# A change to a kernel

A Trainium2 kernel in raw Bass. Each change is traced through the code before it is run; then its result is given, and at the end why.

## The inputs

From the reference program:

~~~python
kernel_name = 'mk_gnn_preln_d4_gnn_r32_810ac8'
~~~

The reference program's inputs, by name, type and shape:

~~~text
x: float32 [3125, 64]
src: int32 [103125]
dst: int32 [103125]
edge_attr_64: float32 [103125, 64]
edge_attr_8: float32 [103125, 8]
edge_weight: float32 [103125]
L0_gnn_W: float32 [64, 64]
L0_gnn_a: float32 [1, 128]
L0_gnn_ln_gamma: float32 [64]
L0_gnn_ln_beta: float32 [64]
L1_gnn_Wk1: float32 [64, 64]
L1_gnn_Wk2: float32 [64, 64]
L1_gnn_Wk3: float32 [64, 576]
L1_gnn_Wv1: float32 [64, 64]
L1_gnn_Wv2: float32 [64, 64]
L1_gnn_Wv3: float32 [64, 576]
L1_gnn_W_logit: float32 [128, 4]
L1_gnn_W_out: float32 [576, 64]
L2_gnn_W: float32 [64, 64]
L2_gnn_a_src: float32 [64]
L2_gnn_a_dst: float32 [64]
L2_gnn_b: float32 [64]
L3_gnn_attn_w: float32 [128]
~~~

## The kernel

This version passes the check below. Parts that the changes do not touch are left out, as marked.

~~~python
from contextlib import ExitStack, contextmanager
import concourse.bass as bass
from concourse import mybir
P = 128
N, D, E = 3125, 64, 103125
NB = -(-N // P)
NP = NB * P
W = 808
K = 4
T = W // K
TW = K * P
S = 8
CT = P // S
CN = -(-T // CT)
PAD_SRC, PAD_DST = NP, NP - 1
GE = 512
GN = P * W // GE
G1 = GN - P
KE = GE // P
WD = 20
# ... lines 21 to 26 stand in the diff
COLS = 512
NJ = -(-N // COLS)
CROW = 3126
# ... lines 30 to 36 left out
C_ID, C_SEL, C_NID = 0, P, P + 4 * P
# ... lines 38 to 40 left out
C_GROUP = C_ALL + COLS
# ... lines 42 to 44 left out
        self.eng, self.sem, self.n, self.var = eng, sem, 0, None
# ... lines 46 to 54 left out
    def do(self, ins):
        self.ran(ins)
        self.settle()
# ... lines 58 to 65 left out
def build(nc, x_in, src_in, dst_in, dst_before, dst_after, ea64, ea8, ew, w0, a0, gam, bet, wk1, wk2, wk3, wv1, wv2, wv3,
          wlog, wout, w2, a2s, a2d, b2, aw3, const, out):
    F32, BF16, F16, I32 = mybir.dt.float32, mybir.dt.bfloat16, mybir.dt.float16, mybir.dt.int32
    ALU, ACT, AX = mybir.AluOpType, mybir.ActivationFunctionType, mybir.AxisListType.X
# ... lines 70 to 83 left out
    with ExitStack() as ctx:
        def sb(name, shape, dt=F32):
            return ctx.enter_context(nc.sbuf_tensor(name, shape, dt))
        def sem(name):
            return ctx.enter_context(nc.semaphore(name))
        cst = sb("cst", [P, C_ALL])
        ident = cst[:, C_ID:C_ID + P]
# ... lines 91 to 94 left out
        eps = sb("eps", [P, 1])
# ... lines 96 to 101 left out
        exist = sb("exist", [P, NB])
        first_end = sb("first_end", [P, 1], I32)
        end_i = sb("end_i", [P, NB], I32)
# ... lines 105 to 110 left out
        feat, score_of, other_of = proj[:, :, 2:D + 2], proj[:, :, 0], proj[:, :, 1]
        main = sb("main", [D, 3, D + 2])
        vrep = sb("vrep", [D, P])
        stat = sb("stat", [P, 4, NB])
        gamb = sb("gamb", [P, D])
        betb = sb("betb", [P, D])
        b2b = sb("b2b", [P, D])
# ... lines 118 to 174 left out
        ht = big_m[0:D, :]
# ... lines 176 to 184 left out
        tmp_n = sb("tmp_n", [P, NB, D])
        agg = sb("agg", [P, NB, D + 1])
# ... lines 187 to 236 left out
        got = c3(NB * D).rearrange("p (b f) -> p b f", b=NB)
# ... lines 238 to 244 left out
        banks = ctx.enter_context(nc.psum_tensor("banks", [P, 8 * COLS], F32))
        ps = [banks[:, i * COLS:(i + 1) * COLS] for i in range(8)]
        phase = sem("phase")
        pe_go, pool_go, dve_go = sem("pe_go"), sem("pool_go"), sem("dve_go")
        dve_steps = sem("dve_steps")
# ... lines 250 to 265 left out
        ln_var, ln_std, h_ready = sem("ln_var"), sem("ln_std"), sem("h_ready")
        ht_ps, ht_sb = sem("ht_ps"), sem("ht_sb")
# ... lines 268 to 275 left out
        arg_ready, exp_ready, p_ready, pv_done = (
            sem("arg_ready"), sem("exp_ready"), sem("p_ready"), sem("pv_done"))
        mt_ps, mt_sb, stat_sb, mrow_ps, mrow_sb = (
            sem("mt_ps"), sem("mt_sb"), sem("stat_sb"), sem("mrow_ps"), sem("mrow_sb"))
        ot_sb, agg_ps = sem("ot_sb"), sem("agg_ps")
        act_q, act_a = sem("act_q"), sem("act_a")
# ... lines 282 to 302 left out
            sem("tv_ps"), sem("y_ps"), sem("dt_sb"), sem("vt_sb"), sem("msg_ps"), sem("msg_sb"),
            sem("msgx_ps"), sem("run_sb"))
# ... lines 305 to 311 stand in the diff
            eng.wait_ge(phase, 5 * k)
        def at(sem_, value, eng):
# ... lines 314 to 318 left out
        def each(first, last, body):
            for b in range(first, last):
                body(b, b % 4, b // 4, b // 2)
        @block.sync
        def _(sp):
            sp.dma_start(walkc, const[:, C_ALL:C_END]).then_inc(walk_in, 16)
            for tile, rows in ((dgi, dst_in), (sgi, src_in)):
                rows = rows.rearrange("p w -> (p w)").rearrange("(g n) -> g n", n=GE)
                sp.dma_start(tile[:, 0, :], rows[0:P, :]).then_inc(walk_in, 16)
                sp.dma_start(tile[0:G1, 1, :], rows[P:GN, :]).then_inc(walk_in, 16)
            rows = dst_before.rearrange("p w -> (p w)").rearrange("(g n) -> g n", n=GE)
            with nc.allow_non_contiguous_dma(reason="one number of each group"):
                sp.dma_start(last_dst[:, 0:1], rows[0:P, 0:1]).then_inc(walk_in, 16)
                sp.dma_start(last_dst[0:G1, 1:2], rows[P:GN, 0:1]).then_inc(walk_in, 16)
# ... lines 333 to 349 left out
            for dest, row in ((gamb, gam), (betb, bet), (b2b, b2)):
                sp.dma_start(dest[:, :], row.rearrange("(o d) -> o d", o=1).to_broadcast([P, D])).then_inc(wloaded, 16)
# ... lines 352 to 438 left out
            def p1_load(t, par):
                sp.dma_start(eat[par], ea64[bass.ds(t, 1), :, :].rearrange("o p f -> (o p) f")).then_inc(ea_in[par], 16)
            def p1_first(t, par):
                sp.dma_start(first[par], placed_v[:, bass.ds(t * (K * D), K * D)]).then_inc(first_in[par], 16)
# ... lines 443 to 445 left out
            def p1_rows(t, par, n):
                sp.wait_ge(gathered[par], n)
                sp.dma_start(xs_dump[:, bass.ds(t * (K * D), K * D)], xs[par]).then_inc(xs_out[par], 16)
            def p1_value(t, par):
                sp.wait_ge(h2v_sb, t + 1)
                sp.dma_start(hs_dump[bass.ds(t, 1), :, :].rearrange("o d n -> (o d) n"), h2v[par][0:D, :]).then_inc(hs_out[par], 16)
            full = K * 16
            def p1_turn(t, par, n, more=True):
# ... lines 454 to 461 left out
                    p1_components(t, par)
                if t:
# ... lines 464 to 470 stand in the diff
            for par in range(2):
                p1_components(par, par)
# ... lines 473 to 489 left out
            barrier(sp, 2)
            sp.dma_start(wedge, ew).then_inc(split_in, 16)
            barrier(sp, 3)
            sp.wait_ge(setup_p, 2)
            def p2_rows(t, par):
                sp.dma_start(xs2[par], xs_dump[:, bass.ds(t * (K * D), K * D)]).then_inc(tile_in[par], 16)
            def p2_hidden(t, par):
                for k in range(2):
                    sp.dma_start(hv[par][k * D:(k + 1) * D, :], hs_dump[bass.ds(t, 1), :, :].rearrange("o p f -> (o p) f")).then_inc(hidden_in[par], 16)
                    sp.dma_start(sht2[par][D * k:D * k + 3 * S, :], sh_rows[1, t // CT, :, t % CT * TW:(t % CT + 1) * TW]).then_inc(hidden_in[par], 16)
            def p2_store(t, par):
                sp.wait_ge(run_sb, t + 1)
                sp.dma_start(run_v[:, bass.ds(t * (K * D), K * D)], run[par]).then_inc(run_out[par], 16)
# ... lines 503 to 515 left out
                p2_store(t, t % 2)
            for par in range(2):
                sp.wait_ge(run_out[par], 16 * (T // 2))
# ... lines 519 to 527 stand in the diff
            sp.wait_ge(x_out, 32)
        @block.gpsimd
        def _(pool):
# ... lines 531 to 534 left out
            for i in range(-(-WN // WIDE)):
                if i >= 2:
                    pool.wait_ge(relaid_sb, 2 * i - 2)
                for w in range(i * WIDE, min(i * WIDE + WIDE, WN)):
                    pool.indirect_dma_start(out=win[i % 2][:, (w % WIDE) * BW:(w % WIDE + 1) * BW], out_offset=None, in_=slots,
                                            in_offset=bass.IndirectOffsetOnAxis(ap=slot_i[:, w:w + 1], axis=0)).then_inc(win_in[i % 2], 16)
                if i == 1:
                    pool.wait_ge(rows_ready, 1)
                for b in range(3 * i - 3, min(3 * i, NB)) if i else ():
                    if b >= 3:
                        pool.wait_ge(row_counted, b - 2)
                    pool.indirect_dma_start(out=found[b % 3], out_offset=None, in_=dst_in,
                                            in_offset=bass.IndirectOffsetOnAxis(ap=row_i[:, b:b + 1], axis=0)).then_inc(row_found[b % 3], 16)
            barrier(pool, 1)
            pool.wait_ge(p_ready, NB)
            pool.wait_ge(agg_ps, 4)
# ... lines 551 to 558 stand in the diff
            pool.indirect_dma_start(out=seed[:, :], out_offset=None, in_=h_table,
                                    in_offset=bass.IndirectOffsetOnAxis(ap=dsti[:, 0:1], axis=0)).then_inc(seed_in, 16)
            def p1_gather(t, par, n):
# ... lines 562 to 567 left out
                for k in range(K):
                    pool.indirect_dma_start(out=xs[par][:, k * D:(k + 1) * D], out_offset=None, in_=h_table,
                                            in_offset=bass.IndirectOffsetOnAxis(ap=gidx[par][:, k:k + 1], axis=0)).then_inc(gathered[par], 16)
# ... lines 571 to 575 left out
            barrier(pool, 2)
            barrier(pool, 3)
# ... lines 578 to 594 left out
            def p2_xa(t, par):
                pool.wait_ge(tile_in[par], (t // 2 + 1) * 16)
                at(xa_ps, t - 1, pool)
                ac = logit[:, bass.ds(t * K, K), :]
                o = xa[par].rearrange("p (c f) -> p c f", c=K)
                i0 = xs2[par].rearrange("p (c f) -> p c f", c=K)
                for hd, (lo, hi) in enumerate(HEADS):
                    pool.tensor_tensor(o[:, :, lo:hi], i0[:, :, lo:hi], ac[:, :, hd:hd + 1].to_broadcast([P, K, hi - lo]), ALU.mult)
                pool.tensor_tensor(x0[par].rearrange("p (c f) -> p c f", c=K), i0, ac[:, :, 0:1].to_broadcast([P, K, D]), ALU.mult).then_inc(xa_sb, 1)
# ... lines 604 to 608 left out
            barrier(pool, 4)
            pool.wait_ge(chain_d, 14)
            pool.indirect_dma_start(out=run_rows, out_offset=bass.IndirectOffsetOnAxis(ap=first_end[:, 0:1], axis=0),
                                    in_=carryc[:, :], in_offset=None, compute_op=ALU.add, oob_is_err=True).then_inc(carry_out, 16)
# ... lines 613 to 622 stand in the diff
            def over_groups(dest, left, right):
                for h, n in enumerate((P, G1)):
                    last = pe.matmul(dest, left(h, n), right[h][0:n, :], start=h == 0, stop=h == 1)
                return last
# ... lines 627 to 639 left out
            def step(s, r):
# ... lines 641 to 645 left out
                for k in range(KE):
                    last = pe.matmul(ps[4 + r % 2][:, 0:BW], row_hot[r][:, k * P:(k + 1) * P], col_hot[r][:, k * BW:(k + 1) * BW],
                                     start=k == 0, stop=k == KE - 1)
                last.then_inc(counted_ps, 1)
# ... lines 650 to 659 left out
            for k in range(2):
                last = pe.transpose(ps[1 + k][0:D, 0:D], wtmp[:, k, :], ident[0:D, 0:D])
            last.then_inc(setup_a, 1)
            pe.wait_ge(setup_d, 5)
            pe.matmul(ps[3][0:D, 0:2], wtmp[:, 0, :], vtmp[:, 0, :], start=True, stop=True)
# ... lines 665 to 673 stand in the diff
                for b in range(NB):
                    last = pe.matmul(ps[b // 7][:, (b % 7) * (D + 2):(b % 7 + 1) * (D + 2)], ht[:, b * P:(b + 1) * P], main[:, k, :],
                                     start=True, stop=True)
                    if b % 7 == 6 or b == NB - 1:
                        last.then_inc(proj_ps, 1)
                for j in range(NJ) if k == 0 else ():
                    if j == 4:
                        pe.wait_ge(proj_sb, 4)
                    n = min(COLS, NP - j * COLS)
                    pe.matmul(ps[(4 + j) % 8][:, 0:n], vrep[:, :], ht[:, j * COLS:j * COLS + n], start=True, stop=True).then_inc(brow_ps, 1)
            def sums(base, rows):
                def body(b, par, i):
# ... lines 686 to 688 left out
                    for j in range(NJ):
                        n = min(COLS, N - j * COLS)
                        last = pe.matmul(ps[j][0:rows, 0:n], proj[:, b, 2:rows + 2] if base else lw[par][:, :], ptile[par][:, j * COLS:j * COLS + n],
                                         start=b == 0, stop=b == NB - 1)
                        if b == NB - 1 or j == NJ - 1:
                            last.then_inc(pv_done, 1)
# ... lines 695 to 700 left out
            def back(k, rows):
                for b in range(NB):
# ... lines 703 to 706 left out
                    last = pe.transpose(ps[b // 7][:, (b % 7) * rows:(b % 7 + 1) * rows], ot[0:rows, b * P:(b + 1) * P], ident[0:rows, 0:rows])
                    if b % 7 == 6 or b == NB - 1:
                        last.then_inc(agg_ps, 1)
# ... lines 710 to 723 left out
            def tb(t, j):
                rows = slice(D * (j % 2), D * (j % 2 + 1))
                pe.matmul(ps[5 + j % 2][:, :], sel[rows, j, :], sht[t % 2][rows, :], start=True, stop=True).then_inc(tb_ps, 1)
            def kmm(t, j):
                pe.wait_ge(bt_sb, t * 4 + j + 1)
                for k in range(2):
                    last = pe.matmul(ps[7][k * D:(k + 1) * D, 0:TW // 2], k3[j], bt[j][:, k * (TW // 2):(k + 1) * (TW // 2)], start=j == 0, stop=j == 3)
# ... lines 731 to 737 left out
            def p1_hidden(t):
# ... lines 739 to 742 left out
                for k in range(2):
                    last = pe.matmul(ps[1 + k][:, 0:TW // 2], w1[k * D:(k + 1) * D, :], eat[t % 2][k * D:(k + 1) * D, :], start=True, stop=True)
                last.then_inc(h1_ps, 1)
            def p1_logits(t):
                pe.wait_ge(prod_sb, t + 1)
                at(lg_sb, t // 4, pe)
                for g in range(2):
                    for o in range(2):
                        part = 2 * g + o
                        last = pe.matmul(ps[0][32 * part:32 * part + 32, 0:P], wl[:, t % 4, o, :], prod[t % 2][:, o * (TW // 2) + g * P:o * (TW // 2) + (g + 1) * P],
# ... lines 753 to 758 left out
            def p1_transpose(t):
                pe.wait_ge(u_ready, t + 1)
                at(ut_sb, t, pe)
                for g in range(2):
                    last = pe.transpose(ps[1][:, TW // 2 + g * P:TW // 2 + (g + 1) * P], u[t % 2][:, g * P:(g + 1) * P], ident)
# ... lines 764 to 808 left out
            def p2_basis(t, j):
                at(dt_sb, t * 4 if j < 2 else t * 4 + 2, pe)
                rows = slice(D * (j % 2), D * (j % 2 + 1))
                pe.matmul(ps[3 + j % 2][:, :], sel[rows, j, :], sht2[t % 2][rows, :], start=True, stop=True).then_inc(tv_ps, 1)
            def p2_value(t, j):
                at(vt_sb, t * 5 - 1 if j < 2 else t * 5 + 2, pe)
                rows = slice(j % 2 * D, (j % 2 + 1) * D)
                pe.matmul(ps[5 + j % 2][:, :], v3[j][rows, :], hv[t % 2][rows, :], start=True, stop=True).then_inc(y_ps, 1)
            def p2_own(t):
                at(vt_sb, t * 5, pe)
                for half in range(2):
                    last = pe.matmul(ps[1][half * D:(half + 1) * D, 0:TW // 2], v3[4][:, 0:D],
                                     hv[t % 2][:, half * (TW // 2):(half + 1) * (TW // 2)], start=True, stop=True)
                last.then_inc(y_ps, 1)
            def p2_message(j):
                for k in range(2):
                    if j < 4:
                        last = pe.matmul(ps[2][k * D:(k + 1) * D, 0:TW // 2], wo[j], vt[j][:, k * (TW // 2):(k + 1) * (TW // 2)], start=j == 0, stop=False)
                    else:
                        last = pe.matmul(ps[2][k * D:(k + 1) * D, 0:TW // 2], wo[4 + k], vt[4], start=False, stop=True)
                return last
            def p2_turned(t):
# ... lines 831 to 834 left out
                for g in range(2):
                    last = pe.transpose(ps[0][:, g * P:(g + 1) * P], xa[t % 2][:, g * P:(g + 1) * P], ident)
                last.then_inc(xa_ps, 1)
            def p2_back(t):
                pe.wait_ge(msg_sb, t + 1)
                at(msgr_sb, t, pe)
                for g in range(2):
                    last = pe.transpose(ps[7][:, g * P:(g + 1) * P], msgt[:, g * P:(g + 1) * P], ident)
# ... lines 843 to 870 left out
            barrier(pe, 4)
# ... lines 872 to 874 left out
            barrier(pe, 5)
            for k, layer in enumerate((2, 3)):
                node_stage(1 + k, layer)
                pe.wait_ge(maxed, NB * (k + 1))
                for b in range(NB):
                    last = pe.transpose(ps[b // 4][:, (b % 4) * P:(b % 4 + 1) * P], big_m[:, b * P:(b + 1) * P], ident)
                    if b % 4 == 3 or b == NB - 1:
                        last.then_inc(mt_ps, 1)
                pe.wait_ge(mt_sb, NJ * (k + 1))
                for i in range(2):
                    pe.wait_ge(stat_sb, 2 * k + i + 1)
                    for b in range(NB):
# ... lines 887 to 889 left out
                        last = pe.transpose(ps[bank % 8][:, (b % 4) * P:(b % 4 + 1) * P], stat[:, 2 + i, b:b + 1].to_broadcast([P, P]), ident)
                        if b % 4 == 3 or b == NB - 1:
                            last.then_inc(mrow_ps, 1)
# ... lines 893 to 909 stand in the diff
                    act.activation(brow[:, j * COLS:j * COLS + n], ps[(4 + j) % 8][:, 0:n], ACT.Copy).then_inc(brow_sb, 1)
            def evac(k, rows):
                for j in range(NJ):
                    n = min(COLS, N - j * COLS)
                    act.wait_ge(pv_done, PV * k + NB + j)
                    act.activation(ot[0:rows, j * COLS:j * COLS + n], ps[j][0:rows, 0:n], ACT.Copy).then_inc(ot_sb, 1)
            act.wait_ge(left_go, 1)
            def distance(s, r):
                at(left_ready, s - 3, act)
                for k in range(KE):
                    last = act.activation(apart[r % 4][:, k * P:(k + 1) * P], iota16[:, 0:P], ACT.Abs, bias=minus_key[:, k, bass.ds(s, 1)])
                last.then_inc(apart_sb, 1)
            def left(s, r):
                act.wait_ge(apart_sb, s + 1)
                at(counted_ps, s - 3, act)
                act.activation(row_hot[r], apart[r], ACT.Relu, bias=ones[:, 0:1], scale=-1.0).then_inc(left_ready, 1)
# ... lines 926 to 932 left out
                    left(i * 8 + (8 + j), j % 4)
            for s in range(SL - 8, SL):
# ... lines 935 to 941 stand in the diff
            def l0_mask(b, r, quarter, half):
                act.wait_ge(c4_in[r], quarter * 16 + 16)
# ... lines 944 to 946 left out
                act.activation(mask[r % 2], ctile4[r], ACT.Relu, bias=big[:, :], scale=-BIG).then_inc(masked, 1)
            def l0_score(b, r):
                act.wait_ge(bias_ready, b + 1)
                at(exp_ready, b - 1, act)
                act.activation(stile[r % 2], brow[:, 0:N], ACT.Identity, bias=mx[r][:, 0:1], scale=0.2).then_inc(scored, 1)
            def l0_exp(b, r):
                act.wait_ge(arg_ready, b + 1)
                at(pv_done, b - 1, act)
                act.activation(ptile[r % 2], stile[r % 2], ACT.Exp).then_inc(exp_ready, 1)
# ... lines 956 to 967 left out
            l0_exp(NB - 3, (NB - 3) % 4)
            l0_score(NB - 1, (NB - 1) % 4)
# ... lines 970 to 977 stand in the diff
                at(h2v_ps, t - 1, act)
                act.activation(h1[t % 2].rearrange("p (k n) -> p k n", k=2), banks[:, COLS:3 * COLS].rearrange("p (k n) -> p k n", k=2)[:, :, 0:TW // 2],
# ... lines 980 to 988 left out
            def keep_logits(t):
                act.wait_ge(lg_ps, t + 1)
                at(fold_ps, t // 4, act)
                act.activation(lgt, ps[0][:, 0:P], ACT.Copy).then_inc(lg_sb, 1)
            def keep_folded(k):
                n = min(4, T - 4 * k) * K
                act.wait_ge(fold_ps, k + 1)
                act.activation(logit[:, 4 * k * K:4 * k * K + n, :].rearrange("p c h -> p (c h)"), ps[2][:, TW // 2:TW // 2 + n * 4], ACT.Copy).then_inc(fold_sb, 1)
            def p1_turned(t, par):
                act.wait_ge(ut_ps, t + 1)
                at(prod_sb, t - 1, act)
                act.activation(ut[par], ps[1][:, TW // 2:TW], ACT.Copy).then_inc(ut_sb, 1)
# ... lines 1001 to 1013 left out
            barrier(act, 2)
            act.wait_ge(act_q, 1)
            act.activation(logit, logit, ACT.Exp).then_inc(act_a, 1)
            act.wait_ge(act_q, 2)
            act.activation(logit, logit, ACT.Sqrt).then_inc(act_a, 1)
            barrier(act, 3)
            def p2_message(t):
                act.wait_ge(msg_ps, t + 1)
                at(msgx_ps, t, act)
                act.activation(msgt, ps[2][:, 0:TW // 2], ACT.Copy).then_inc(msg_sb, 1)
            def p2_turned(t, r):
                act.wait_ge(xa_ps, t + 1)
                at(dt_sb, t * 4 - 8, act)
                for half in range(2):
                    for k in range(2):
                        copied = act.activation(xat[r][half * D:(half + 1) * D, k * (TW // 2):(k + 1) * (TW // 2)],
                                                ps[0][k * D:(k + 1) * D, 0:TW // 2], ACT.Copy)
                copied.then_inc(xat_sb, 1)
                at(vt_sb, t * 5 - 10, act)
                act.activation(x0t[r], ps[0][:, TW // 2:TW], ACT.Copy).then_inc(xat_sb, 1)
            def p2_back(t):
                act.wait_ge(msgx_ps, t + 1)
                at(run_sb, t, act)
                act.activation(msgr, ps[7][:, 0:TW // 2], ACT.Copy).then_inc(msgr_sb, 1)
            for t in range(-1, T + 2):
                if 0 <= t - 2:
                    p2_message(t - 2)
                if t + 1 < T:
                    p2_turned(t + 1, (t + 1) % 3)
# ... lines 1043 to 1051 stand in the diff
                    act.wait_ge(mrow_ps, 2 * NJ * k + j + 1)
                    act.activation(big_m[:, j * COLS:j * COLS + n], ps[j][:, 0:n], ACT.Copy).then_inc(mrow_sb, 1)
                def score(b, r):
                    act.activation(stile4[r], big_m[:, 0:N], ACT.Identity,
                                   bias=proj[:, b, 0:1]).then_inc(scored, 1)
                def exp(b, r):
                    act.wait_ge(arg_ready, b + (NB * (1 + k) + 1))
                    at(pv_done, b + (PV * (1 + k) - 1), act)
                    act.activation(ptile[r % 2], stile4[r], ACT.Exp).then_inc(exp_ready, 1)
# ... lines 1061 to 1069 left out
                score(3, 3)
                each(1, NB - 3, turn)
                for b in range(NB - 3, NB):
# ... lines 1073 to 1081 stand in the diff
            do, ran, settle = st.do, st.ran, st.settle
            V = nc.vector
            def signal(s_):
                dve.drain().then_inc(s_, 1)
            ran(V.memset(x[:, :, :], 0.0))
            signal(setup_d)
            ran(V.memset(zeros, 0.0))
            signal(setup_d)
# ... lines 1090 to 1092 left out
            halves = ((0, slice(0, P)), (1, slice(0, G1)))
# ... lines 1094 to 1180 left out
            ran(V.tensor_reduce(out=nfull[:, 1:2], in_=same_next[:, :], op=ALU.min, axis=AX))
            signal(setup_d)
# ... lines 1183 to 1186 left out
            do(V.tensor_tensor(c3_, frow.rearrange("p (o n) -> p o n", o=1).to_broadcast([P, NB, P]),
                               nid.rearrange("p (b o) -> p b o", o=1).to_broadcast([P, NB, P]), ALU.is_le))
            do(V.tensor_reduce(out=cnt, in_=c3_, op=ALU.add, axis=AX))
            do(V.tensor_scalar(row_f, cnt, -1.0, 0.0, ALU.add, ALU.max))
            do(V.tensor_copy(out=row_i[:, :], in_=row_f))
            signal(rows_ready)
# ... lines 1193 to 1196 left out
            ran(V.tensor_copy(out=main[:, 2, 2:D + 2], in_=ident[0:D, 0:D]))
            signal(setup_d)
            dve.wait_ge(setup_a, 3)
            ran(V.tensor_copy(out=main[:, 0, 0:2], in_=ps[3][0:D, 0:2]))
            ran(V.tensor_copy(out=main[:, 1, 0:2], in_=ps[4][0:D, 0:2]))
            settle()
# ... lines 1203 to 1229 stand in the diff
                dve.wait_ge(win_in[i % 2], 16 * (WIDE * (i // 2) + n))
                w4 = win[i % 2].rearrange("p (w b d) -> p b w d", w=WIDE, b=NB)
# ... lines 1232 to 1236 left out
                for b in range(3 * i - 3, min(3 * i, NB)) if i else ():
                    dve.wait_ge(row_found[b % 3], 16 * (b // 3 + 1))
                    at(row_counted, b, dve)
                    V.scalar_tensor_tensor(junk_b, found[b % 3], nid[:, b:b + 1], ones[:, 0:1].to_broadcast([P, W]),
# ... lines 1241 to 1245 left out
            signal(counted)
            dve.wait_ge(shifted, 1)
            do(V.tensor_tensor(exist[:, :], cnt, ps[3][:, 0:NB], ALU.subtract))
            do(V.tensor_scalar(exist[:, :], exist[:, :], 1.0, None, ALU.min))
# ... lines 1250 to 1256 left out
            barrier(dve, 1)
            def l0_top(b, r, between=None):
# ... lines 1259 to 1263 left out
                V.tensor_tensor_reduce(out=unused, in0=brow[:, 0:N], in1=mask[r % 2], scale=1.0, scalar=-3.0e38,
                                       op0=ALU.subtract, op1=ALU.max, accum_out=m[:, 0:1]).then_inc(row_maxed, 1)
# ... lines 1266 to 1271 left out
                V.scalar_tensor_tensor(m[:, 0:1], sc, 0.2, m[:, 2:3], ALU.mult, ALU.subtract).then_inc(bias_ready, 1)
# ... lines 1273 to 1275 left out
            def l0_back(b, r):
                at(pv_done, b - 1, dve)
# ... lines 1278 to 1282 left out
                do(V.reciprocal(out=m[:, 2:3], in_=m[:, 2:3]))
                V.tensor_scalar(lw[par][:, 0:D], feat[:, b, :], m[:, 2:3], None, ALU.mult).then_inc(p_ready, 1)
# ... lines 1285 to 1287 left out
            do(V.tensor_reduce(out=lowest[:, :], in_=brow[:, 0:N], op=ALU.min, axis=AX))
# ... lines 1289 to 1292 left out
            l0_turn(1, 1, 0, 0)
            each(2, NB - 2, l0_turn)
# ... lines 1295 to 1320 stand in the diff
                    dve.wait_ge(raw_in[r], 16 * (c // 2 + 1))
                    at(split_out[r], 16 * 6 * (c // 2), dve)
# ... lines 1323 to 1329 left out
                elif i % 4 == 2:
                    ran(V.tensor_tensor(v, v, high, ALU.subtract))
                elif i % 4 == 3:
                    ran(V.tensor_copy(out=mid, in_=v))
                elif i == 4:
                    ran(V.tensor_tensor(low, v, mid, ALU.subtract))
                else:
                    V.tensor_tensor(low, v, mid, ALU.subtract).then_inc(split_sb, 1)
# ... lines 1338 to 1459 left out
            V.tensor_tensor(logit, logit, seg, ALU.subtract).then_inc(act_q, 1)
            dve.wait_ge(act_a, 1)
# ... lines 1462 to 1466 left out
            V.tensor_scalar(logit, logit, 0.0, None, ALU.max).then_inc(act_q, 1)
            barrier(dve, 3)
# ... lines 1469 to 1488 left out
            barrier(dve, 4)
# ... lines 1490 to 1494 left out
            do(V.tensor_copy(out=gate_b[:, :], in_=ps[1][0:D, 0:P]))
            do(V.tensor_tensor_scan(chainr[:, 1:P + 1], gate_f[:, :], gate_b[:, :], 0.0, ALU.mult, ALU.add))
# ... lines 1497 to 1508 stand in the diff
                    dve.wait_ge(mask_in[r], quarter * 16 + (16 + (7 if r == 0 else 6) * 16 * k))
                    at(maxed, b + NB * k, dve)
                    if b == 0:
                        V.tensor_scalar(big_m[:, 0:N], mask4[r], proj[:, b, 0:1], -1.0, ALU.subtract, ALU.mult).then_inc(maxed, 1)
                    else:
                        V.scalar_tensor_tensor(big_m[:, 0:N], mask4[r], proj[:, b, 0:1], big_m[:, 0:N], ALU.subtract, ALU.max,
# ... lines 1515 to 1517 left out
                for j in range(NJ):
                    n = min(4, NB - 4 * j)
                    dve.wait_ge(mt_ps, NJ * k + j + 1)
                    V.tensor_reduce(out=mxt[:, 4 * j:4 * j + n], in_=ps[j][:, 0:n * P].rearrange("p (b n) -> p b n", b=n),
                                    op=ALU.max, axis=AX).then_inc(mt_sb, 1)
                dve.wait_ge(mt_sb, NJ * (k + 1))
                do(V.tensor_tensor(stat[:, 0, :], mxt[:, :], other_of, ALU.add))
                do(V.scalar_tensor_tensor(stat[:, 1, :], stat[:, 0, :], slope, stat[:, 0, :], ALU.mult, ALU.max))
                V.tensor_tensor(stat[:, 2, :], other_of, stat[:, 1, :], ALU.subtract).then_inc(stat_sb, 1)
                V.scalar_tensor_tensor(stat[:, 3, :], other_of, slope, stat[:, 1, :], ALU.mult, ALU.subtract).then_inc(stat_sb, 1)
                ran(V.tensor_scalar(slope_score[:, :], score_of, slope, None, ALU.mult))
                for j in range(NJ):
                    n = min(COLS, NP - j * COLS)
                    dve.wait_ge(mrow_ps, 2 * NJ * k + NJ + j + 1)
                    ran(V.tensor_copy(out=brow[:, j * COLS:j * COLS + n], in_=ps[(NJ + j) % 8][:, 0:n]))
                settle()
                def mid(b, r):
                    dve.wait_ge(scored, b + (NB * (1 + k) + 1))
                    V.scalar_tensor_tensor(stile4[r], brow[:, 0:N], slope_score[:, bass.ds(b, 1)], stile4[r], ALU.add, ALU.max).then_inc(arg_ready, 1)
                def rear(b, r, half):
# ... lines 1538 to 1540 left out
                    at(pv_done, b + (PV * (1 + k) - 1), dve)
# ... lines 1542 to 1545 left out
                mid(0, 0)
                mid(1, 1)
                each(0, NB - 2, turn)
# ... lines 1549 to 1572 stand in the diff
           "L1_gnn_W_logit", "L1_gnn_W_out", "L2_gnn_W", "L2_gnn_a_src", "L2_gnn_a_dst", "L2_gnn_b",
           "L3_gnn_attn_w", "const")
def kernel(**inputs):
# ... lines 1576 to 1578 left out
    def rows(a, fill, shape):
        a = np.asarray(a)
        full = np.full((P * W,) + a.shape[1:], fill, a.dtype)
        full[:E] = a
        return full.reshape(shape)
    arrays = {k: np.asarray(v) for k, v in inputs.items()}
    src, dst = (rows(arrays[k], f, (P * W,)) for k, f in (("src", PAD_SRC), ("dst", PAD_DST)))
    arrays["src"], arrays["dst"] = src.reshape(P, W), dst.reshape(P, W)
    arrays["dst_before"] = np.concatenate([np.full(1, -1, dst.dtype), dst[:-1]]).reshape(P, W)
    arrays["dst_after"] = np.concatenate([dst[1:], np.full(1, -1, dst.dtype)]).reshape(P, W)
    ea64 = rows(arrays["edge_attr_64"], 0, (P, T, K, D))[:, :, list(ORDER), :].reshape(P, T, 2, 2, D)
    arrays["edge_attr_64"] = ea64.transpose(1, 2, 4, 3, 0).reshape(T, P, TW // 2)
    ea8 = np.zeros((CN * CT, K, P, S), np.float32)
    ea8[:T] = rows(arrays["edge_attr_8"], 0, (P, T, K, S))[:, :, list(ORDER), :].transpose(1, 2, 0, 3)
# ... lines 1593 to 1602 left out
    for part in range(3):
# ... lines 1604 to 1624 left out
~~~

## The check

Each version is built for the chip and then run in the instruction-level simulator with its race detector on. The run must end, and the outputs must be finite and agree with the reference within bounds. A version can fail by a data race, a semaphore race, a deadlock, NaN or inf, wrong values, a read of memory that it has not written, or a refusal by the build. The simulator fills memory that was never written with NaN and refuses most reads of bytes that still belong to an earlier tile.

## Change 1, to the kernel above

~~~diff
--- before.py
+++ after.py
@@ -21,6 +21,7 @@
 WN = -(-N // WD)
 BW = NB * WD
 SL = 360
+HALVES = ((0, 14), (14, NB))
 PV = NB - 1 + -(-N // 512)
 WIDE = 16
 assert GN + WN - 1 <= SL and SL % 8 == 0
@@ -305,7 +306,7 @@
         half_ps = sem("half_ps")
         msgr_sb, pool_steps = sem("msgr_sb"), sem("pool_steps")
         run_out = [sem(f"run_out{i}") for i in range(2)]
-        carry_out, sums_in = sem("carry_out"), sem("sums_in")
+        carry_out, sums_in = sem("carry_out"), [sem(f"sums_in{i}") for i in range(2)]
         x_ready, x_out = sem("x_ready"), sem("x_out")
         def barrier(eng, k):
             eng.drain().then_inc(phase, 1)
@@ -464,7 +465,7 @@
                     p1_value(t - 1, 1 - par)
             for par in range(2):
                 p1_load(par, par)
-            sp.wait_ge(h_ready, 2)
+            sp.wait_ge(h_ready, 4)
             sp.dma_start(h_table[0:NP, :].rearrange("(b p) f -> p b f", p=P), h[:, :, :]).then_inc(table_out, 16)
             store_components(0)
             components_stored(0)
@@ -519,9 +520,11 @@
             barrier(sp, 4)
             barrier(sp, 5)
             for k, layer in enumerate((2, 3)):
+                if k:
+                    sp.wait_ge(pv_done, PV * 2)
                 load_pass(mask_rows, mask4, mask_in, maxed, NB * k)
                 load_pass(c_rows, ctile, c_in, p_ready, NB * (1 + k))
-                barrier(sp, 6 + k)
+            barrier(sp, 6)
             sp.wait_ge(x_ready, 1)
             sp.dma_start(out[0:(NB - 1) * P, :].rearrange("(b p) f -> p b f", p=P), x[:, 0:NB - 1, :]).then_inc(x_out, 16)
             sp.dma_start(out[(NB - 1) * P:N, :], x[0:N - (NB - 1) * P, NB - 1, :]).then_inc(x_out, 16)
@@ -551,8 +554,9 @@
             for v in (wb, wl, k3[4], wo[4], wo[5], sht[0], sht[1]):
                 z = pool.memset(v, 0.0)
             z.then_inc(setup_p, 1)
-            pool.wait_ge(h_ready, 2)
             for b in range(NB):
+                if b in (0, HALVES[1][0]):
+                    pool.wait_ge(h_ready, 3 if b == 0 else 4)
                 pool.indirect_dma_start(out=placed, out_offset=bass.IndirectOffsetOnAxis(ap=start_i[:, b:b + 1], axis=0),
                                         in_=h[:, b, :], in_offset=None).then_inc(placed_out, 16)
             pool.wait_ge(table_out, 32)
@@ -613,10 +617,9 @@
             pool.wait_ge(carry_out, 16)
             for b in range(NB):
                 pool.indirect_dma_start(out=got[:, b, :], out_offset=None, in_=run_rows,
-                                        in_offset=bass.IndirectOffsetOnAxis(ap=end_i[:, b:b + 1], axis=0)).then_inc(sums_in, 16)
+                                        in_offset=bass.IndirectOffsetOnAxis(ap=end_i[:, b:b + 1], axis=0)).then_inc(sums_in[b >= HALVES[1][0]], 16)
             barrier(pool, 5)
-            for k in range(2):
-                barrier(pool, 6 + k)
+            barrier(pool, 6)
         @block.tensor
         def _(pe):
             pe.wait_ge(setup_d, 3)
@@ -665,9 +668,10 @@
             pe.matmul(ps[4][0:D, 0:2], wtmp[:, 2, :], vtmp[:, 1, :], start=True, stop=True).then_inc(setup_a, 1)
             pe.wait_ge(setup_d, 6)
             def node_stage(k, layer):
-                pe.wait_ge(h_ready, layer + 1)
                 for b in range(NB):
-                    last = pe.transpose(ps[b // 4][0:D, (b % 4) * P:(b % 4 + 1) * P], h[:, b, :], ident)
+                    if b in (0, HALVES[1][0]):
+                        pe.wait_ge(h_ready, 2 * layer + (1 if b == 0 else 2))
+                    last = pe.transpose(ps[(4 + b // 4) % 8][0:D, (b % 4) * P:(b % 4 + 1) * P], h[:, b, :], ident)
                     if b % 4 == 3 or b == NB - 1:
                         last.then_inc(ht_ps, 1)
                 pe.wait_ge(ht_sb, NJ * (k + 1))
@@ -893,17 +897,18 @@
                 pe.wait_ge(mrow_sb, NJ * (k + 1))
                 sums(NB * (1 + k), D + 1)
                 back(1 + k, D + 1)
-                barrier(pe, 6 + k)
+            barrier(pe, 6)
         @block.scalar
         def _(act):
-            def deviation(n):
+            def deviation(n, part):
+                r = slice(*HALVES[part])
                 act.wait_ge(ln_var, n)
-                act.activation(stat[:, 3, :], stat[:, 2, :], ACT.Sqrt, bias=eps[:, :], scale=1.0 / D).then_inc(ln_std, 1)
+                act.activation(stat[:, 3, r], stat[:, 2, r], ACT.Sqrt, bias=eps[:, :], scale=1.0 / D).then_inc(ln_std, 1)
             def node_stage(k):
                 for j in range(NJ):
                     n = min(COLS, NP - j * COLS)
                     act.wait_ge(ht_ps, NJ * k + j + 1)
-                    act.activation(ht[:, j * COLS:j * COLS + n], ps[j][0:D, 0:n], ACT.Copy).then_inc(ht_sb, 1)
+                    act.activation(ht[:, j * COLS:j * COLS + n], ps[(4 + j) % 8][0:D, 0:n], ACT.Copy).then_inc(ht_sb, 1)
                 for j in range(NJ) if k == 0 else ():
                     n = min(COLS, NP - j * COLS)
                     act.wait_ge(brow_ps, j + 1)
@@ -935,7 +940,8 @@
                 if s + 1 < SL:
                     distance(s + 1, (s + 1) % 4)
                 left(s, s % 4)
-            deviation(1)
+            for part in range(2):
+                deviation(1 + part, part)
             node_stage(0)
             act.wait_ge(placed_zeroed, 16 * -(-W * D // CROW))
             barrier(act, 1)
@@ -970,8 +976,9 @@
             l0_exp(NB - 2, (NB - 2) % 4)
             l0_exp(NB - 1, (NB - 1) % 4)
             evac(0, D)
-            deviation(2)
-            deviation(3)
+            for part in range(2):
+                deviation(3 + 2 * part, part)
+                deviation(4 + 2 * part, part)
             act.wait_ge(setup_p, 1)
             def p1_hidden(t):
                 act.wait_ge(h1_ps, t + 1)
@@ -1043,9 +1050,12 @@
                 if 0 <= t - 2:
                     p2_back(t - 2)
             barrier(act, 4)
+            deviation(7, 0)
             barrier(act, 5)
             for k, layer in enumerate((2, 3)):
-                deviation(4 + k)
+                if k:
+                    deviation(9, 0)
+                deviation(8 + 2 * k, 1)
                 node_stage(1 + k)
                 for j in range(NJ):
                     n = min(COLS, NP - j * COLS)
@@ -1073,9 +1083,11 @@
                     exp(b, b % 4)
                 evac(1 + k, D + 1)
                 if layer == 3:
-                    act.wait_ge(act_q, 3)
-                    act.activation(tmp_n[:, :, :], h[:, :, :], ACT.Exp).then_inc(act_a, 1)
-                barrier(act, 6 + k)
+                    for part in range(2):
+                        r = slice(*HALVES[part])
+                        act.wait_ge(act_q, 3 + part)
+                        act.activation(tmp_n[:, r, :], h[:, r, :], ACT.Exp).then_inc(act_a, 1)
+            barrier(act, 6)
         @block.vector
         def _(dve):
             st = Steps(dve, dve_steps)
@@ -1203,27 +1215,29 @@
             ran(V.tensor_scalar(vrep[:, :], ones[0:D, :], main[:, 0, 1:2], None, ALU.mult))
             signal(setup_d)
             def bc(v):
-                return v.rearrange("p (b o) -> p b o", o=1).to_broadcast([P, NB, D])
-            def norm(src, dest, n, relu=0):
-                do(V.tensor_reduce(out=stat[:, 0, :], in_=src, op=ALU.add, axis=AX))
-                do(V.tensor_scalar(stat[:, 1, :], stat[:, 0, :], 1.0 / D, None, ALU.mult))
-                do(V.tensor_tensor(dest, src, bc(stat[:, 1, :]), ALU.subtract))
-                do(V.tensor_tensor(tmp_n[:, :, :], dest, dest, ALU.mult))
-                V.tensor_reduce(out=stat[:, 2, :], in_=tmp_n[:, :, :], op=ALU.add, axis=AX).then_inc(ln_var, 1)
+                return v.rearrange("p (b o) -> p b o", o=1).to_broadcast([P, v.shape[1], D])
+            def norm(src, dest, n, part, relu=0):
+                r = slice(*HALVES[part])
+                do(V.tensor_reduce(out=stat[:, 0, r], in_=src[:, r, :], op=ALU.add, axis=AX))
+                do(V.tensor_scalar(stat[:, 1, r], stat[:, 0, r], 1.0 / D, None, ALU.mult))
+                do(V.tensor_tensor(dest[:, r, :], src[:, r, :], bc(stat[:, 1, r]), ALU.subtract))
+                do(V.tensor_tensor(tmp_n[:, r, :], dest[:, r, :], dest[:, r, :], ALU.mult))
+                V.tensor_reduce(out=stat[:, 2, r], in_=tmp_n[:, r, :], op=ALU.add, axis=AX).then_inc(ln_var, 1)
                 dve.wait_ge(ln_std, n)
-                do(V.reciprocal(out=stat[:, 0, :], in_=stat[:, 3, :]))
-                do(V.tensor_tensor(dest, dest, bc(stat[:, 0, :]), ALU.mult))
+                do(V.reciprocal(out=stat[:, 0, r], in_=stat[:, 3, r]))
+                do(V.tensor_tensor(dest[:, r, :], dest[:, r, :], bc(stat[:, 0, r]), ALU.mult))
                 if relu:
-                    V.tensor_scalar(dest, dest, 0.0, None, ALU.max).then_inc(h_ready, 1)
+                    V.tensor_scalar(dest[:, r, :], dest[:, r, :], 0.0, None, ALU.max).then_inc(h_ready, 1)
                     dve.wait_ge(h_ready, relu)
-            def node_stage(k, layer):
-                norm(x[:, :, :], h[:, :, :], (1, 3, 4, 5)[layer], layer + 1)
+            def projections(k):
                 for g in range(4):
                     n = min(7, NB - 7 * g)
                     dve.wait_ge(proj_ps, 4 * k + g + 1)
                     V.tensor_copy(out=proj[:, 7 * g:7 * g + n, 0:D + 2], in_=ps[g][:, 0:n * (D + 2)].rearrange("p (b f) -> p b f", b=n)).then_inc(proj_sb, 1)
                 dve.wait_ge(proj_sb, 4 * (k + 1))
-            node_stage(0, 0)
+            for part in range(2):
+                norm(x, h, 1 + part, part, 1 + part)
+            projections(0)
             dve.wait_ge(brow_sb, NJ)
             for i in range(-(-WN // WIDE)):
                 n = min(WIDE, WN - i * WIDE)
@@ -1295,26 +1309,28 @@
             l0_mid(NB - 1, (NB - 1) % 4)
             l0_back(NB - 2, (NB - 2) % 4)
             l0_back(NB - 1, (NB - 1) % 4)
-            def collect(k, rows):
-                for g in range(4):
+            def collect(k, rows, part):
+                for g in (0, 1) if part == 0 else (2, 3):
                     n = min(7, NB - 7 * g)
                     dve.wait_ge(agg_ps, 4 * k + g + 1)
                     ran(V.tensor_copy(out=agg[:, 7 * g:7 * g + n, 0:rows], in_=ps[g][:, 0:n * rows].rearrange("p (b f) -> p b f", b=n)))
                 settle()
             def row_bc(v):
-                return v.rearrange("p (o f) -> p o f", o=1).to_broadcast([P, NB, D])
+                return v.rearrange("p (o f) -> p o f", o=1)
             def clear_tail(k):
                 dve.wait_ge(pv_done, PV * (k + 1))
                 V.memset(ot[:, N:NP], 0.0).then_inc(ot_clear, 1)
             clear_tail(0)
-            collect(0, D)
-            a64 = agg[:, :, 0:D]
-            do(V.tensor_tensor(h[:, :, :], a64, feat, ALU.add))
-            norm(h[:, :, :], h[:, :, :], 2)
-            do(V.tensor_tensor(h[:, :, :], h[:, :, :], row_bc(gamb[:, :]), ALU.mult))
-            do(V.tensor_tensor(h[:, :, :], h[:, :, :], row_bc(betb[:, :]), ALU.add))
-            do(V.tensor_tensor(x[:, :, :], x[:, :, :], h[:, :, :], ALU.add))
-            norm(x[:, :, :], h[:, :, :], 3, 2)
+            for part in range(2):
+                r = slice(*HALVES[part])
+                row = [P, r.stop - r.start, D]
+                collect(0, D, part)
+                do(V.tensor_tensor(h[:, r, :], agg[:, r, 0:D], feat[:, r, :], ALU.add))
+                norm(h, h, 3 + 2 * part, part)
+                do(V.tensor_tensor(h[:, r, :], h[:, r, :], row_bc(gamb[:, :]).to_broadcast(row), ALU.mult))
+                do(V.tensor_tensor(h[:, r, :], h[:, r, :], row_bc(betb[:, :]).to_broadcast(row), ALU.add))
+                do(V.tensor_tensor(x[:, r, :], x[:, r, :], h[:, r, :], ALU.add))
+                norm(x, h, 4 + 2 * part, part, 3 + part)
             def split_step(c, i):
                 r = c % 2
                 if i == 0:
@@ -1497,12 +1513,16 @@
             flipped()
             ran(V.tensor_scalar(carryc[:, :], ps[2][:, 0:D], same_prev[:, 0:1], None, ALU.mult))
             signal(chain_d)
-            dve.wait_ge(sums_in, NB * 16)
-            do(V.tensor_tensor(got, got, bc(exist[:, :]), ALU.mult))
-            do(V.tensor_tensor(x[:, :, :], x[:, :, :], got, ALU.add))
-            barrier(dve, 5)
+            for part in range(2):
+                r = slice(*HALVES[part])
+                dve.wait_ge(sums_in[part], (r.stop - r.start) * 16)
+                do(V.tensor_tensor(got[:, r, :], got[:, r, :], bc(exist[:, r]), ALU.mult))
+                do(V.tensor_tensor(x[:, r, :], x[:, r, :], got[:, r, :], ALU.add))
+                if part:
+                    barrier(dve, 5)
+                norm(x, h, 7 + part, part, 5 + part)
             for k, layer in enumerate((2, 3)):
-                node_stage(1 + k, layer)
+                projections(1 + k)
                 slope = (0.2, 0.01)[k]
                 ran(V.memset(big_m[:, N:NP], -BIG))
                 def largest(b, r, quarter, half):
@@ -1549,24 +1569,29 @@
                 for b in range(NB - 2, NB):
                     rear(b, b % 4, b // 2)
                 clear_tail(1 + k)
-                collect(1 + k, D + 1)
-                do(V.tensor_scalar(stat[:, 0, :], agg[:, :, D], 1e-9, None, ALU.max))
-                do(V.reciprocal(out=stat[:, 1, :], in_=stat[:, 0, :]))
-                do(V.tensor_tensor(agg[:, :, 0:D], agg[:, :, 0:D], bc(stat[:, 1, :]), ALU.mult))
-                if layer == 2:
-                    do(V.tensor_tensor(agg[:, :, 0:D], agg[:, :, 0:D], row_bc(b2b[:, :]), ALU.add))
-                    do(V.tensor_scalar(h[:, :, :], agg[:, :, 0:D], 0.3, None, ALU.mult))
-                    do(V.tensor_tensor(h[:, :, :], h[:, :, :], agg[:, :, 0:D], ALU.max))
-                else:
-                    V.tensor_scalar(h[:, :, :], agg[:, :, 0:D], 0.0, None, ALU.min).then_inc(act_q, 1)
-                    dve.wait_ge(act_a, 3)
-                    do(V.tensor_scalar(tmp_n[:, :, :], tmp_n[:, :, :], -1.0, None, ALU.add))
-                    do(V.tensor_scalar(h[:, :, :], agg[:, :, 0:D], 0.0, None, ALU.max))
-                    do(V.tensor_tensor(h[:, :, :], h[:, :, :], tmp_n[:, :, :], ALU.add))
-                do(V.tensor_tensor(x[:, :, :], x[:, :, :], h[:, :, :], ALU.add))
-                if layer == 3:
-                    signal(x_ready)
-                barrier(dve, 6 + k)
+                for part in range(2):
+                    r = slice(*HALVES[part])
+                    collect(1 + k, D + 1, part)
+                    do(V.tensor_scalar(stat[:, 0, r], agg[:, r, D], 1e-9, None, ALU.max))
+                    do(V.reciprocal(out=stat[:, 1, r], in_=stat[:, 0, r]))
+                    do(V.tensor_tensor(agg[:, r, 0:D], agg[:, r, 0:D], bc(stat[:, 1, r]), ALU.mult))
+                    if layer == 2:
+                        do(V.tensor_tensor(agg[:, r, 0:D], agg[:, r, 0:D], row_bc(b2b[:, :]).to_broadcast([P, r.stop - r.start, D]), ALU.add))
+                        do(V.tensor_scalar(h[:, r, :], agg[:, r, 0:D], 0.3, None, ALU.mult))
+                        do(V.tensor_tensor(h[:, r, :], h[:, r, :], agg[:, r, 0:D], ALU.max))
+                        do(V.tensor_tensor(x[:, r, :], x[:, r, :], h[:, r, :], ALU.add))
+                        norm(x, h, 9 + part, part, 7 + part)
+                    else:
+                        V.tensor_scalar(h[:, r, :], agg[:, r, 0:D], 0.0, None, ALU.min).then_inc(act_q, 1)
+            for part in range(2):
+                r = slice(*HALVES[part])
+                dve.wait_ge(act_a, 3 + part)
+                do(V.tensor_scalar(tmp_n[:, r, :], tmp_n[:, r, :], -1.0, None, ALU.add))
+                do(V.tensor_scalar(h[:, r, :], agg[:, r, 0:D], 0.0, None, ALU.max))
+                do(V.tensor_tensor(h[:, r, :], h[:, r, :], tmp_n[:, r, :], ALU.add))
+                do(V.tensor_tensor(x[:, r, :], x[:, r, :], h[:, r, :], ALU.add))
+            signal(x_ready)
+            barrier(dve, 6)
 _INPUTS = ("x", "src", "dst", "dst_before", "dst_after", "edge_attr_64", "edge_attr_8", "edge_weight",
            "L0_gnn_W", "L0_gnn_a", "L0_gnn_ln_gamma", "L0_gnn_ln_beta",
            "L1_gnn_Wk1", "L1_gnn_Wk2", "L1_gnn_Wk3", "L1_gnn_Wv1", "L1_gnn_Wv2", "L1_gnn_Wv3",
~~~

### Trace

1. Hunks in order.
- `HALVES = ((0, 14), (14, NB))`; NB = 25, NP = 3200, NJ = 7, PV = 24 + 7 = 31.
- `sums_in` becomes two semaphores.
- sp waits `h_ready` 4 before the `h_table` store.
- sp drops one barrier, adds `pv_done >= PV * 2` before the second mask pass.
- pool waits `h_ready` 3 at b = 0 and 4 at b = 14; the `got` gathers signal by half; barrier 7 is gone.
- PE `node_stage` waits per half and transposes into `ps[(4 + b // 4) % 8]`.
- act: `deviation(n, part)`, `ht` copy from the moved banks, `deviation(7, 0)` before barrier 5, Exp by half.
- dve: `bc`, `norm`, `collect`, `row_bc` by half; `projections` is the rest of the old `node_stage`, still whole; `barrier(dve, 5)` sits inside the last-half iteration; layer tails by half.

2. `h_ready` values. DVE increments with relu = 1, 2 (layer 0), 3, 4 (layer 1 input), 5, 6 (`5 + part`), 7, 8 (`7 + part`). PE waits `2 * layer + 1` and `+ 2`: 1, 2 for layer 0; 5, 6 for layer 2; 7, 8 for layer 3. Pool takes 3 and 4, sp takes 4. All agree.

3. `ln_var`/`ln_std`. DVE order is 1, 2; then 3, 4 on part 0 and 5, 6 on part 1; 7; 8; 9; 10. Act issues (1,0), (2,1), (3,0), (4,0), (5,1), (6,1), (7,0), (8,1), (9,0), (10,1). Number and half match each time. Does 7 form a cycle with barrier 5? Act serves it between barriers 4 and 5, DVE asks before its barrier 5, and pool issues all 25 gathers before its own. No cycle.

4. Phase counts. `eng.wait_ge(phase, 5 * k)`: each of five engines now has barriers 1 to 6, total 30. sp reaches barrier 6 after issuing the passes and only then waits `x_ready`; DVE signals `x_ready` before its barrier 6. Closed.

5. `sums_in`. Part 0 receives 14 gathers, 224; the wait is 14*16 = 224. Part 1: 11*16 = 176. Both are full sums, so no partial count can pass. DVE touches `got[:, 0:14, :]` while the DMAs write columns 14 to 24: disjoint. Part 1's `x` add ends in `do` before the barrier drains.

6. Transpose banks. b = 0..3 go to bank 4; b = 12..15 to bank 7; b = 16..19 to bank 0; b = 24 to bank 2. Act copies j from `ps[(4 + j) % 8]` after `ht_ps` j + 1, and bank 7 is signalled at b = 15, after both halves' tiles. Projections write banks 0 to 3 only after `ht_sb` reaches NJ*(k+1), so banks 0, 1, 2 are evacuated. The `vrep` matmuls into banks 4 to 7 follow the same wait. In setup, DVE reads `ps[3]` and `ps[4]`, settles, and signals with `vrep`; PE waits `setup_d` 6 before `node_stage`, and `h_ready` 1 also comes after those reads in DVE's stream.

7. Layer 2 to layer 3 without the barrier. `back` fills banks 0..3 (seven blocks each, four in bank 3). Part 0 = b 0..13 = g 0, 1 exactly; part 1 = g 2, 3. After `h_ready` 7 PE writes banks 4..7 while DVE reads banks 2 and 3: different banks, so no collision. After `h_ready` 8 both collects are settled and PE may write 0..2. Were banks 4..6 evacuated by act's `evac`? `back` reads `ot` for b = 24, which comes from j = 6; its wait stands in left-out lines 703 to 706, and PE issues all of `back` first.

8. `ht` aliases `big_m[0:D]`. Layer 3's `ht` copies follow act's own layer-2 scores, whose completion lies behind `arg_ready`, `exp_ready` and `pv_done`. DVE's `memset(big_m[:, N:NP])` follows `projections`, hence PE's last read of `ht`. Closed by `proj_ps`.

9. Early mask loads. `pv_done` for layer 0 ends at 31, for layer 2 at 62 = PV*2. All layer-2 `maxed`, `arg_ready`, `exp_ready` and `p_ready` work feeds those matmuls, so mask, c and ptile buffers are free and no `mask_in` wait of layer 2 is pending. The new overlap is with layer 2's tail, which uses `ot`, `agg` and `h` among others; whether `mask4` shares bytes with `ot` stands in left-out lines. `agg` and `tmp_n` are separate `sb` tensors.

10. Layer-3 tail. `act_q` goes 3, 4 and `act_a` goes 3, 4. Act reads `h[:, r]` and writes `tmp_n[:, r]`; DVE rewrites `h[:, r]` only after `act_a` 3 + part. The unsettled `min` reads `agg` part 0, while the next collect writes agg columns 14..24. `clear_tail` and `evac` write disjoint columns of `ot`. Closed.

11. Layer 0's tail is the delicate one. Formerly `collect(0, D)` read banks 0..3 at once; now banks 2 and 3 are read only after part 0's two norms and `h_ready` 3. PE's `p1_hidden(0)` writes `ps[1]` and `ps[2]`. Its `eat` load is issued by sp before the `h_ready` wait. What holds PE back? The guard is in left-out lines. A guard through components, `sht` or `split_sb` still follows both halves in DVE order, since `split_step` comes after the loop. A guard by an old count such as `h_ready` 2 would now be too weak, but no such line is printed, and every printed consumer was renumbered. This stays open without a printed fault.

12. Pool scatter. `h[:, b, :]` for b < 14 after `h_ready` 3; DVE then writes only columns 14..24 of `h`. The next write to part 0 is norm 7, after barriers 2 to 4. The `h_table` store has `h_ready` 4.

13. Shapes. `bc` broadcasts `[P, 14]` or `[P, 11]` to D; `exist[:, r]` and `stat[:, 1, r]` are two-dimensional. `row_bc` gives `[P, 1, D]` and each printed caller adds `.to_broadcast` with 14 or 11 rows. `norm(x, h, ...)` slices tensors directly, as `x[:, :, :]` did. The last ops remain fp32 with one PSUM input at most. One additional semaphore is used; the full count is not printed.

14. Weighing. All printed counts, banks and halves agree. The riskiest new access is the delayed read of `ps[2]` and `ps[3]` in layer 0 against PE's next phase; its closing line is left out. For the layer-3 overlap the closing lines are `(4 + b // 4) % 8` with the g split at 14. The forecast is a pass, with a data race as the main alternative.

Verdict before the run: it passes the check (chance of passing: 77 in 100).

### Result

The version passed the check. It also gave the right result on a Trainium2 chip.

## Why change 1 passed

A near version failed with a data race:

~~~text
PsumBankConflict: PSUM bank conflict (core 0): DVE READ(banks) and the earlier PE WRITE(banks) both use PSUM bank 2, partitions 0-31, and nothing orders them: the earlier instruction is PE instruction #12233 and engine DVE is only synchronized with PE instructions through #12217.
Prior Instruction I-35240 :  PE Matmult out=[dt.float32@banks_set+1408:[[4096, 64], [1, 128]]] in=[dt.float32@cst_set:[[985, 128], [1, 128]], dt.float32@h_set+704:[[1600, 128], [1, 64]]] start_tensor_calc=True stop_tensor_calc=True is_transpose=True tile_size=(128, 64) tile_position=(0, 0)  update:S[ht_ps]++1
[cut]
~~~

From that version to this one:

~~~diff
--- before.py
+++ after.py
@@ -672,5 +672,5 @@
                     if b in (0, HALVES[1][0]):
                         pe.wait_ge(h_ready, 2 * layer + (1 if b == 0 else 2))
-                    last = pe.transpose(ps[b // 4][0:D, (b % 4) * P:(b % 4 + 1) * P], h[:, b, :], ident)
+                    last = pe.transpose(ps[(4 + b // 4) % 8][0:D, (b % 4) * P:(b % 4 + 1) * P], h[:, b, :], ident)
                     if b % 4 == 3 or b == NB - 1:
                         last.then_inc(ht_ps, 1)
@@ -909,5 +909,5 @@
                     n = min(COLS, NP - j * COLS)
                     act.wait_ge(ht_ps, NJ * k + j + 1)
-                    act.activation(ht[:, j * COLS:j * COLS + n], ps[j][0:D, 0:n], ACT.Copy).then_inc(ht_sb, 1)
+                    act.activation(ht[:, j * COLS:j * COLS + n], ps[(4 + j) % 8][0:D, 0:n], ACT.Copy).then_inc(ht_sb, 1)
                 for j in range(NJ) if k == 0 else ():
                     n = min(COLS, NP - j * COLS)
~~~

The fragile place is the start of layer 3. `norm(x, h, 9 + part, part, 7 + part)` now raises `h_ready` to 7 while part 1 of layer 2's sums still waits in PSUM. PE may then transpose blocks 0 to 13 while DVE runs `collect(1 + k, D + 1, part)` for g = 2 and 3, which reads banks 2 and 3.

The near version wrote those blocks with `ps[b // 4]`. Its message names a PE transpose at `banks_set+1408` with input `h_set+704`: 1408 lies in bank 2 (1024 to 1535), and 704 / 64 = 11, so the block is b = 11. A DVE read of bank 2 is unordered with it. The message gives no DVE operand, so the part 1 `collect` of layer 2 is the likely partner.

Here `ps[(4 + b // 4) % 8]` puts blocks 0 to 13 in banks 4 to 7. Blocks 16 to 24 go to banks 0 to 2, but PE issues them only after `h_ready` 8, behind both collects. The ScalarE copy reads `ps[(4 + j) % 8]`, the same banks.

The deciding rule is the PSUM page's, and the message applies it: two engines must not touch one bank and quadrant at once. It also says the hardware does not arbitrate, so the near version would be at risk on a chip (not run).

The trace in hindsight. Step 7 decided it: it separates PE's banks 4..7 from DVE's banks 2 and 3, and makes banks 0..2 wait for `h_ready` 8. That is what the near version lacked.

Steps 7, 9 and 11 lean on left-out lines: the waits inside `back`, the placement of `mask4`, and what holds PE before `p1_hidden`. Step 11 left the last one open, and step 14 ranked it the riskiest, although the near run points to the transposes. The pass shows that the checker found no fault in any of the three; it does not show which hidden line orders them. The chip run gave the right result.

To carry over. When a whole-tensor stage is split in halves and the first half releases the next stage early, list the PSUM banks that the second half has still to read and check that the released matmuls or transposes write none of them until the second signal.
